# A change to a kernel

A Trainium2 kernel in Tile for eight cores. Each change is traced through the code before it is run; then its result is given, and at the end why.

## The inputs

From the reference program:

~~~python
kernel_name = 'mk_seq_preln_d1_jaxref_r4_aba6a8'
~~~

The reference program's inputs, by name, type and shape, before any split over the cores:

~~~text
L0_attn_x: bfloat16 [8, 1024, 256]
L0_attn_gamma: bfloat16 [256]
L0_attn_Wq: bfloat16 [256, 1024]
L0_attn_Wkv: bfloat16 [256, 2048]
L0_attn_W_bilinear: bfloat16 [16, 64, 64]
L0_attn_Wo: bfloat16 [1024, 256]
L0_ffn_ln1_g: bfloat16 [256]
L0_ffn_ln1_b: bfloat16 [256]
L0_ffn_w1: bfloat16 [1024, 256]
L0_ffn_b1: bfloat16 [1024]
L0_ffn_ln2_g: bfloat16 [1024]
L0_ffn_ln2_b: bfloat16 [1024]
L0_ffn_w2: bfloat16 [256, 1024]
L0_ffn_b2: bfloat16 [256]
~~~

## The kernel

This version passes the check below.

~~~python
import numpy as np
import concourse.bass as bass
import concourse.tile as tile
from concourse import mybir
FP32 = mybir.dt.float32
FP16 = mybir.dt.float16
BF16 = mybir.dt.bfloat16
ACT = mybir.ActivationFunctionType
ALU = mybir.AluOpType
AX = mybir.AxisListType
N = 1024
DIM = 256
NT = 8
NP = 8
EPS = 1e-5
def input_shard_spec():
    return {"L0_attn_x": (("core_a", "core_b", "hbm"), None, None)}
def _tables():
    d = 64
    theta = (1.0 / np.float32(10000.0) ** (np.arange(0, d, 2, dtype=np.float32) / np.float32(d))).astype(np.float32)
    fr = np.arange(N, dtype=np.float32)[:, None] * theta[None, :]
    emb = np.concatenate([fr, fr], axis=-1).astype(np.float32)
    c, s = np.cos(emb).T, np.sin(emb).T
    idx = np.arange(64)
    sgn = np.where(idx % 2 == 0, -1.0, 1.0)[:, None]
    cos2 = np.concatenate([c, c], 0)
    sin_signed = np.concatenate([s * sgn] * 2, 0)
    sin_partner = np.concatenate([s[idx ^ 1] * -sgn] * 2, 0)
    perm = (np.arange(128)[None, :] * 8 + np.arange(8)[:, None]).reshape(-1)
    tab = np.stack([cos2, sin_signed, sin_partner], 1)[:, :, perm].astype(np.float16)
    return tab
def kernel(tc, ins, outs):
    nc = tc.nc
    I = {k[3:]: v[tuple(slice(None) for _ in v.shape)] for k, v in ins.items()}
    out = outs[0]
    tab_np = _tables()
    tab_d = nc.inline_tensor(tab_np, name="rope_tab")
    eye_d = nc.inline_tensor(np.eye(128, dtype=np.float16), name="eye16")
    from contextlib import ExitStack
    with ExitStack() as st:
        cp = st.enter_context(tc.sbuf_pool(name="const", bufs=1))
        wp = st.enter_context(tc.sbuf_pool(name="work", bufs=2))
        dp = st.enter_context(tc.tile_pool(name="dram", bufs=1, space=bass.MemoryType.DRAM))
        psS = st.enter_context(tc.psum_pool(name="psS", bufs=3))
        psM = st.enter_context(tc.psum_pool(name="psM", bufs=2))
        evacs = []
        def late(f, *a, **k):
            evacs.append(lambda: f(*a, **k))
        def flush():
            for f in evacs:
                f()
            evacs.clear()
        qlive = set()
        held = [0]
        used = [0]
        def mtile(shape, dt=FP32):
            return psM.tile(shape, dt, name="m", tag="m")
        ET = mybir.EngineType
        st.enter_context(tc.manual_schedule(engines={ET.PE, ET.DVE, ET.Activation, ET.Pool, ET.SP}))
        x_sb = cp.tile([128, NT, DIM], BF16, name="x_sb")
        xv = I["attn_x"][0].rearrange("(p t) d -> p t d", p=128)
        wq = cp.tile([128, 2, 1024], BF16, name="wq")
        wkv = cp.tile([128, 2, 2048], BF16, name="wkv")
        wkv_v = I["attn_Wkv"].rearrange("(c p) n -> p c n", p=128)
        ident = cp.tile([128, 128], FP16, name="ident")
        identb = cp.tile([128, 128], BF16, name="identb")
        vecs = cp.tile([128, 6, 2], BF16, name="vecs")
        tab = cp.tile([128, 3, 1024], FP16, name="tab")
        bd = cp.tile([128, NP, 128], BF16, name="bd")
        bdp = cp.tile([128, NP, 128], BF16, name="bdp")
        wo = cp.tile([128, 8, DIM], BF16, name="wo")
        b1f = cp.tile([128, 8], FP32, name="b1f")
        hv = cp.tile([128, 3, 8], BF16, name="hv")
        b2bc = cp.tile([128, DIM], BF16, name="b2bc")
        wt = wp.tile([128, 2, 8, DIM], BF16, name="g", tag="g", bufs=1)
        wz = wp.tile([128, 2, 8, DIM], BF16, name="gq", tag="gq", bufs=1)
        w1t = wt[:, 0].rearrange("p a b -> p (a b)")
        w2t = wt[:, 1].rearrange("p a b -> p (a b)")
        neg = wz[:, 0].rearrange("p a b -> p (a b)")
        nc.sync.dma_start(out=x_sb[:, 0:4], in_=xv[:, 0:4])
        nc.scalar.dma_start(out=x_sb[:, 4:8], in_=xv[:, 4:8])
        nc.gpsimd.dma_start(out=ident[:], in_=eye_d[:, :])
        nc.vector.memset(bd[:], 0.0)
        nc.vector.memset(bdp[:], 0.0)
        nc.gpsimd.dma_start(out=vecs[:, 0, :], in_=I["attn_gamma"].rearrange("(c p) -> p c", p=128), allow_slow_non_contiguous=True)
        nc.sync.dma_start(out=wkv[:, :, 0:1024], in_=wkv_v[:, :, 0:1024])
        nc.scalar.dma_start(out=wq[:], in_=I["attn_Wq"].rearrange("(c p) n -> p c n", p=128))
        nc.sync.dma_start(out=tab[:], in_=tab_d[:, :, :])
        W = I["attn_W_bilinear"]
        for par in range(2):
            o = 64 * par
            wv_ = W[par::2].rearrange("q d e -> d q e")
            (nc.sync if par else nc.scalar).dma_start(out=bd[o:o + 64, :, o:o + 64], in_=wv_)
            (nc.sync if par else nc.scalar).dma_start(out=bdp[o:o + 64:2, :, o:o + 64], in_=wv_[1::2])
            (nc.sync if par else nc.scalar).dma_start(out=bdp[o + 1:o + 64:2, :, o:o + 64], in_=wv_[0::2])
        def late_loads():
            nc.sync.dma_start_transpose(out=w1t.rearrange("p (a b) -> p a b", a=2), in_=I["ffn_w1"])
            nc.sync.dma_start_transpose(out=wt[:, 1], in_=I["ffn_w2"])
        def late_loads2():
            nc.gpsimd.dma_start(out=wkv[:, :, 1024:2048], in_=wkv_v[:, :, 1024:2048])
            nc.gpsimd.dma_start(out=hv[:, 1, :], in_=I["ffn_ln2_g"].rearrange("(c p) -> p c", p=128), allow_slow_non_contiguous=True)
            nc.gpsimd.dma_start(out=hv[:, 2, :], in_=I["ffn_ln2_b"].rearrange("(c p) -> p c", p=128), allow_slow_non_contiguous=True)
            nc.gpsimd.dma_start(out=vecs[:, 1, :], in_=I["ffn_ln1_g"].rearrange("(c p) -> p c", p=128), allow_slow_non_contiguous=True)
            nc.gpsimd.dma_start(out=vecs[:, 2, :], in_=I["ffn_ln1_b"].rearrange("(c p) -> p c", p=128), allow_slow_non_contiguous=True)
            nc.gpsimd.dma_start(out=hv[:, 0, :], in_=I["ffn_b1"].rearrange("(c p) -> p c", p=128), allow_slow_non_contiguous=True)
            nc.gpsimd.dma_start(out=b2bc[:], in_=I["ffn_b2"].partition_broadcast(128))
            nc.gpsimd.dma_start(out=wo[:], in_=I["attn_Wo"].rearrange("(c p) n -> p c n", p=128))
        st6 = cp.tile([128, NT, 6], FP32, name="st6")
        mv = cp.tile([128, NT, 2], FP32, name="mv")
        rr = cp.tile([128, NT], FP32, name="rr")
        xnT = cp.tile([128, 2, N], FP16, name="xnT")
        xh = cp.tile([128, NT, DIM], FP16, name="xh")
        gam = cp.tile([128, 2], FP32, name="gam")
        nc.gpsimd.tensor_copy(out=identb[:], in_=ident[:])
        mhalf = cp.tile([128, NT], FP32, name="mhalf")
        nc.gpsimd.memset(mhalf[:], -0.5)
        nc.gpsimd.tensor_copy(out=gam[:], in_=vecs[:, 0, :])
        def double_rstd(r, var, n):
            nc.gpsimd.tensor_scalar(out=r, in0=var, scalar1=1.0 + EPS, scalar2=EPS * EPS, op0=ALU.mult, op1=ALU.add)
            nc.gpsimd.tensor_tensor(out=r, in0=r, in1=mhalf[:, 0:n], op=ALU.pow)
        for h in range(2):
            for t in range(4 * h, 4 * h + 4):
                nc.vector.bn_stats(out=st6[:, t, :], in_=x_sb[:, t, :])
                nc.vector.bn_aggr(out=mv[:, t, :], in_=st6[:, t, :])
            double_rstd(rr[:, 4 * h:4 * h + 4], mv[:, 4 * h:4 * h + 4, 1], 4)
        for h in range(2):
            for t in range(4 * h, 4 * h + 4):
                nc.vector.tensor_scalar(out=xh[:, t, :], in0=x_sb[:, t, :], scalar1=mv[:, t, 0:1],
                                        scalar2=rr[:, t:t + 1], op0=ALU.subtract, op1=ALU.mult)
            for c in range(2):
                pt = mtile([128, 512], FP16)
                for i in range(4):
                    t = 4 * h + i
                    nc.tensor.transpose(out=pt[:, i * 128:(i + 1) * 128], in_=xh[:, t, c * 128:(c + 1) * 128], identity=ident[:])
                if c == 0:
                    nc.vector.tensor_scalar(out=xnT[:, c, h * 512:(h + 1) * 512], in0=pt[:], scalar1=gam[:, c:c + 1], scalar2=None, op0=ALU.mult)
                else:
                    nc.scalar.activation(out=xnT[:, c, h * 512:(h + 1) * 512], in_=pt[:], func=ACT.Copy, scale=gam[:, c:c + 1])
        kt = cp.tile([128, NP, N], FP16, name="kt")
        va = cp.tile([128, NT, 16, 65], FP16, name="va")
        qt = cp.tile([128, NP, 512], FP16, name="qt")
        nc.gpsimd.memset(va[:, :, :, 64:65], 1.0)
        def g_k(p):
            kraw = wp.tile([128, N], FP16, name="kraw")
            for j in range(2):
                while held[0] or used[0]:
                    yield
                ps = mtile([128, 512])
                used[0] = 1
                for c in range(2):
                    nc.tensor.matmul(ps[:], wkv[:, c, p * 128:(p + 1) * 128], xnT[:, c, j * 512:(j + 1) * 512], start=c == 0, stop=c == 1)
                late(nc.scalar.copy, out=kraw[:, j * 512:(j + 1) * 512], in_=ps[:])
                yield
            kc = wp.tile([128, N], FP16, name="kc")
            ks = wp.tile([128, N], FP16, name="ks")
            for j in range(2):
                s = slice(j * 512, (j + 1) * 512)
                e = nc.vector if p == 0 else nc.gpsimd
                e.tensor_tensor(out=kc[:, s], in0=kraw[:, s], in1=tab[:, 0, s], op=ALU.mult)
                e.tensor_tensor(out=ks[:, s], in0=kraw[:, s], in1=tab[:, 2, s], op=ALU.mult)
            yield
            yield
            yield
            for j in range(2):
                while held[0] or used[0]:
                    yield
                ps = mtile([128, 512])
                used[0] = 1
                nc.tensor.matmul(ps[:], bd[:, p, :], kc[:, j * 512:(j + 1) * 512], start=True, stop=False)
                nc.tensor.matmul(ps[:], bdp[:, p, :], ks[:, j * 512:(j + 1) * 512], start=False, stop=True)
                if j == 0 and p > 0:
                    late(nc.scalar.mul, out=kt[:, p, j * 512:(j + 1) * 512], in_=ps[:], mul=0.125)
                else:
                    late(nc.vector.tensor_scalar, out=kt[:, p, j * 512:(j + 1) * 512], in0=ps[:], scalar1=0.125, scalar2=None, op0=ALU.mult)
                yield
        def g_v(p):
            for tb in range(2):
                while held[0] or used[0]:
                    yield
                ps = mtile([128, 4, 128])
                used[0] = 1
                for i in range(4):
                    t = tb * 4 + i
                    for c in range(2):
                        nc.tensor.matmul(ps[:, i, :], xnT[:, c, t * 128:(t + 1) * 128],
                                         wkv[:, c, 1024 + p * 128:1024 + (p + 1) * 128], start=c == 0, stop=c == 1)
                late(nc.scalar.copy, out=va[:, tb * 4:(tb + 1) * 4, 2 * p:2 * p + 2, 0:64],
                     in_=ps[:].rearrange("p i (h d) -> p i h d", h=2))
                yield
        def g_q(p, half):
            o = half * 512
            while held[0] or used[0] or len(qlive) >= 3:
                yield
            qlive.add((p, half))
            ps = mtile([128, 512])
            used[0] = 1
            for c in range(2):
                nc.tensor.matmul(ps[:], wq[:, c, p * 128:(p + 1) * 128], xnT[:, c, o:o + 512], start=c == 0, stop=c == 1)
            qraw = wp.tile([128, 512], FP16, name="qraw", bufs=3)
            late(nc.scalar.copy, out=qraw[:], in_=ps[:])
            yield
            qsw = wp.tile([128, 512], FP16, name="qsw", bufs=3)
            nc.sync.dma_start(out=qsw[0:128:2, :], in_=qraw[1:128:2, :])
            nc.sync.dma_start(out=qsw[1:128:2, :], in_=qraw[0:128:2, :])
            qa = wp.tile([128, 512], FP16, name="qa", bufs=3)
            eq = nc.vector if (p, half) == (0, 0) else nc.gpsimd
            eq.tensor_tensor(out=qa[:], in0=qraw[:], in1=tab[:, 0, o:o + 512], op=ALU.mult)
            yield
            yield
            yield
            yield
            yield
            qb = wp.tile([128, 512], FP16, name="qb")
            eq.tensor_tensor(out=qb[:], in0=qsw[:], in1=tab[:, 1, o:o + 512], op=ALU.mult)
            qlive.discard((p, half))
            eq.tensor_tensor(out=qt[:, p, :], in0=qa[:], in1=qb[:], op=ALU.add)
            yield
        w1q = cp.tile([128, 2, 1024], BF16, name="w1q")
        gp = cp.tile([128, 8, 256], FP16, name="gp")
        g1s = cp.tile([128, 2, 2], FP32, name="g1s")
        dbc = cp.tile([128, DIM], FP32, name="dbc")
        sc = cp.tile([128, 8], FP32, name="sc")
        ones_bf = cp.tile([128, 1], BF16, name="ones_bf")
        ones16c = cp.tile([128, 1], FP16, name="ones16c")
        onesf = wp.tile([128, 256], FP32, name="onesf", tag="x1")
        ones16 = cp.tile([128, 128], FP16, name="ones16")
        ab = cp.tile([128, 2], FP32, name="ab")
        mn = cp.tile([128, 2], FP32, name="mn")
        g2f = cp.tile([128, 8, 1], FP32, name="g2f")
        def g_prep():
            nc.gpsimd.memset(ones_bf[:], 1.0 / 1024)
            nc.gpsimd.memset(ones16c[:], 1.0 / 1024)
            nc.gpsimd.memset(onesf[:], 1.0)
            nc.gpsimd.memset(ones16[:], 1.0 / 1024)
            nc.gpsimd.tensor_copy(out=b1f[:], in_=hv[:, 0, :])
            nc.gpsimd.tensor_copy(out=g2f[:, :, 0], in_=hv[:, 1, :])
            bb = wp.tile([128, 8, 128], BF16, name="bb", tag="aT")
            nc.gpsimd.tensor_copy(out=bb[:], in_=hv[:, 2, :].unsqueeze(2).to_broadcast([128, 8, 128]))
            while held[0] or used[0]:
                yield
            pm = mtile([128, 2])
            used[0] = 1
            held[0] = 1
            nc.tensor.matmul(pm[:], onesf[:, 0:128], ab[:], start=True, stop=True)
            yield
            nc.vector.tensor_scalar(out=mn[:], in0=pm[:], scalar1=1.0 / (1024 * 256), scalar2=EPS, op0=ALU.mult, op1=ALU.max)
            held[0] = 0
            nc.vector.reciprocal(out=sc[:, 0:2], in_=mn[:])
            nc.vector.reciprocal(out=sc[:, 2:4], in_=sc[:, 0:2])
            yield
            nc.gpsimd.tensor_scalar(out=sc[:, 4:5], in0=sc[:, 1:2], scalar1=sc[:, 1:2], scalar2=-1.0, op0=ALU.mult, op1=ALU.mult)
            nc.gpsimd.tensor_scalar(out=sc[:, 5:6], in0=sc[:, 4:5], scalar1=-EPS, scalar2=None, op0=ALU.mult)
            nc.gpsimd.tensor_scalar(out=g1s[:, 0, :], in0=vecs[:, 1, :], scalar1=sc[:, 2:3], scalar2=None, op0=ALU.mult)
            nc.gpsimd.tensor_scalar(out=g1s[:, 1, :], in0=vecs[:, 2, :], scalar1=sc[:, 2:3], scalar2=None, op0=ALU.mult)
            for src, dst, k in ((w2t, wz[:, 1].rearrange("p a b -> p (a b)"), 1),
                                (w1t, w1q[:].rearrange("p a b -> p (a b)"), 0)):
                nc.vector.tensor_scalar(out=neg, in0=src, scalar1=sc[:, k:k + 1], scalar2=-0.5, op0=ALU.mult, op1=ALU.is_lt)
                yield
                nc.vector.tensor_scalar(out=dst, in0=src, scalar1=sc[:, k:k + 1], scalar2=0.5, op0=ALU.mult, op1=ALU.is_gt)
                yield
                nc.vector.tensor_tensor(out=dst, in0=dst, in1=neg, op=ALU.subtract)
                yield
            w2q = wz[:, 1]
            g2 = xh
            for c in range(8):
                nc.vector.tensor_scalar(out=g2[:, c, :], in0=w2q[:, c, :], scalar1=g2f[:, c, :], scalar2=None, op0=ALU.mult)
                if c % 4 == 3:
                    yield
            yield
            while held[0] or used[0]:
                yield
            pc = mtile([128, DIM])
            used[0] = 1
            held[0] = 1
            for c in range(8):
                nc.tensor.matmul(pc[:], ones16[:], g2[:, c, :], start=c == 0, stop=c == 7)
            yield
            csum = wp.tile([128, DIM], FP16, name="csum", tag="qraw", bufs=3)
            nc.vector.tensor_copy(out=csum[:], in_=pc[:])
            held[0] = 0
            yield
            for c in range(8):
                nc.vector.tensor_tensor(out=gp[:, c, 0:DIM], in0=g2[:, c, :], in1=csum[:], op=ALU.subtract)
                if c % 2 == 1:
                    yield
            while held[0] or used[0]:
                yield
            pd = mtile([128, DIM])
            used[0] = 1
            held[0] = 1
            for c in range(8):
                nc.tensor.matmul(pd[:], bb[:, c, :], w2q[:, c, :], start=c == 0, stop=c == 7)
            yield
            nc.vector.scalar_tensor_tensor(out=dbc[:], in0=pd[:], scalar=sc[:, 3:4], in1=b2bc[:], op0=ALU.mult, op1=ALU.add)
            held[0] = 0
            yield
        SENDS = ((0, 4), (4, 6), (6, 7), (7, 8))
        every = [dp.tile([8, 128, t1 - t0, DIM], BF16, name=f"every{t0}") for t0, t1 in SENDS]
        obuf = cp.tile([128, NT, DIM], BF16, name="obuf")
        x1d = {}
        posted = set()
        out_ready = set()
        normed = set()
        def g_post(t, attn, hslot, hTt):
            aT = wp.tile([128, 8, 128], FP16, name="aT", tag="aT")
            nc.sync.dma_start_transpose(out=aT[:], in_=attn)
            yield
            yield
            yield
            yield
            while held[0] or used[0]:
                yield
            py = mtile([128, DIM])
            held[0] = 1
            used[0] = 1
            for c in range(8):
                nc.tensor.matmul(py[:], aT[:, c, :], wo[:, c, :], start=c == 0, stop=False)
            nc.tensor.matmul(py[:], identb[:], x_sb[:, t, :], start=False, stop=True)
            yield
            x1 = wp.tile([128, DIM], FP32, name="x1")
            late(nc.scalar.copy, out=x1[:], in_=py[:])
            held[0] = 0
            yield
            s6 = wp.tile([128, 6], FP32, name="s6")
            m2 = wp.tile([128, 2], FP32, name="m2")
            r2 = wp.tile([128, 2], FP32, name="r2")
            nc.vector.bn_stats(out=s6[:], in_=x1[:])
            nc.vector.bn_aggr(out=m2[:], in_=s6[:])
            double_rstd(r2[:, 0:1], m2[:, 1:2], 1)
            nc.gpsimd.tensor_scalar(out=r2[:, 1:2], in0=m2[:, 0:1], scalar1=r2[:, 0:1], scalar2=-1.0, op0=ALU.mult, op1=ALU.mult)
            yield
            xd = wp.tile([128, DIM], FP32, name="xd", bufs=5)
            nc.gpsimd.tensor_tensor(out=xd[:], in0=x1[:], in1=dbc[:], op=ALU.add)
            x1d[t] = xd
            yield
            xh1 = wp.tile([128, DIM], FP16, name="xh1")
            late(nc.scalar.activation, out=xh1[:], in_=x1[:], func=ACT.Identity, scale=r2[:, 0:1], bias=r2[:, 1:2])
            yield
            while held[0] or used[0]:
                yield
            pt = mtile([128, 2, 128], FP16)
            used[0] = 1
            for c in range(2):
                nc.tensor.transpose(out=pt[:, c, :], in_=xh1[:, c * 128:(c + 1) * 128], identity=ident[:])
            for c in range(2):
                o = hTt[:, c, hslot * 128:(hslot + 1) * 128]
                late(nc.scalar.activation, out=o, in_=pt[:, c, :], func=ACT.Identity,
                     scale=g1s[:, 0, c:c + 1], bias=g1s[:, 1, c:c + 1])
            posted.add(t)
            yield
        def up1(o, hTs, hc):
            for c in range(2):
                nc.tensor.matmul(o, w1q[:, c, hc * 128:(hc + 1) * 128], hTs[:, c], start=c == 0, stop=c == 1)
        bursts = []
        def g_ffn(tiles, hTt):
            n = 128 * len(tiles)
            while not posted.issuperset(tiles):
                yield
            g = wp.tile([128, 8, 512], FP16, name="g", tag="g", bufs=1)
            gq = wp.tile([128, 8, 512], BF16, name="gq", tag="gq", bufs=1)
            def burst():
                S = psS.tile([128, N], FP32, name="S", tag="S")
                for hc in range(8):
                    o = S[:, (hc % 2) * 512:(hc % 2) * 512 + n]
                    up1(o, hTt[:, :, 0:n], hc)
                    nc.scalar.activation(out=g[:, hc, 0:n], in_=o, func=ACT.Gelu, bias=b1f[:, hc:hc + 1])
                    nc.gpsimd.tensor_tensor(out=gq[:, hc, 0:n], in0=g[:, hc, 0:n], in1=g[:, hc, 0:n], op=ALU.mult)
            bursts.append(burst)
            for _ in range(3 + len(tiles)):
                yield
            for i, t in enumerate(tiles):
                s = slice(i * 128, (i + 1) * 128)
                while held[0] or used[0]:
                    yield
                pq = mtile([128, 2])
                held[0] = 1
                used[0] = 1
                for hc in range(8):
                    nc.tensor.matmul(pq[:, 0:1], g[:, hc, s], ones16c[:], start=hc == 0, stop=hc == 7)
                for hc in range(8):
                    nc.tensor.matmul(pq[:, 1:2], gq[:, hc, s], ones_bf[:], start=hc == 0, stop=hc == 7)
                yield
                q = wp.tile([128, 4], FP32, name="q4")
                nc.scalar.copy(out=q[:, 0:2], in_=pq[:])
                held[0] = 0
                nc.gpsimd.tensor_tensor(out=q[:, 2:3], in0=q[:, 0:1], in1=q[:, 0:1], op=ALU.mult)
                nc.gpsimd.tensor_tensor(out=q[:, 2:3], in0=q[:, 2:3], in1=q[:, 1:2], op=ALU.subtract)
                nc.gpsimd.tensor_scalar(out=q[:, 1:2], in0=q[:, 2:3], scalar1=sc[:, 4:5], scalar2=sc[:, 5:6], op0=ALU.mult, op1=ALU.add)
                nc.gpsimd.tensor_tensor(out=q[:, 3:4], in0=q[:, 1:2], in1=mhalf[:, 0:1], op=ALU.pow)
                while held[0] or used[0]:
                    yield
                po = mtile([128, 256])
                held[0] = 1
                used[0] = 1
                for hc in range(8):
                    nc.tensor.matmul(po[:], g[:, hc, s], gp[:, hc, :], start=hc == 0, stop=hc == 7)
                yield
                nc.vector.scalar_tensor_tensor(out=obuf[:, t, :], in0=po[:], scalar=q[:, 3:4], in1=x1d[t][:], op0=ALU.mult, op1=ALU.add)
                held[0] = 0
                out_ready.add(t)
                yield
        attA = cp.tile([128, 4, 1024], FP16, name="attA")
        attn = {t: cp.tile([128, 1024], FP16, name=f"attn{t}") for t in range(4, 6)}
        for t in range(4):
            attn[t] = attA[:, t]
        attn[6], attn[7] = attA[:, 0], attA[:, 1]
        hA = cp.tile([128, 2, 512], FP16, name="hA")
        hB = cp.tile([128, 2, 512], FP16, name="hB")
        units = [(p, t) for p in range(NP) for t in range(4)] + [(p, t) for t in range(4, 8) for p in range(NP)]
        LAG = 5
        starts = {}
        deadline = {}
        def at(slot, gen, due=None):
            starts.setdefault(slot, []).append(gen)
            deadline[gen] = slot if due is None else due
        gk = {p: g_k(p) for p in range(NP)}
        gq_ = {(p, h): g_q(p, h) for p in range(NP) for h in range(2)}
        gv = {p: g_v(p) for p in range(NP)}
        for p in range(NP):
            b = 8 * p
            at(max(b - 18, 0), gk[p], b - 4)
            at(max(b - 20, 0), gq_[p, 0], b - 6)
            at(max(b - 6, 0), gv[p], b + 6)
            at(36 + 4 * p, gq_[p, 1], 40 + 4 * p)
        at(10, g_prep(), 0)
        for i in range(4):
            at(2 * LAG + 4 * ((28 + i) // 2 + 1) + 1 + 2 * (i % 2), g_post(i, attn[i][:] if i >= 4 else attn[i], i, hA))
        at(86, g_ffn([0, 1, 2, 3], hA))
        for i in range(4, 6):
            at(2 * LAG + 4 * (4 * i + 4) + 1, g_post(i, attn[i][:], i - 4, hB))
        Pt, PTs, Ss, Os = {}, {}, {}, {}
        def finish(g):
            if g in active:
                active.remove(g)
            used[0] = 0
            flush()
            for _ in g:
                flush()
                used[0] = 0
            flush()
        def qk(s):
            p, t = units[s // 2]
            if s % 2 == 0:
                finish(gk[p])
                finish(gq_[p, t // 4])
            par, tl = s % 2, t % 4
            r = slice(64 * par, 64 * par + 64)
            S = psS.tile([128, N], FP32, name="S", tag="S")
            Ss[s] = S
            for j in range(2):
                nc.tensor.matmul(S[:, j * 512:(j + 1) * 512], qt[r, p, tl * 128:(tl + 1) * 128],
                                 kt[r, p, j * 512:(j + 1) * 512], start=True, stop=True)
        nms = {}
        def soft_max(s):
            nm = nms[s] = wp.tile([128, 1], FP32, name="nm", bufs=6)
            nc.vector.tensor_reduce(out=nm[:], in_=Ss[s][:], axis=AX.X, op=ALU.max, negate=True)
        def soft_exp(s):
            u, par = s // 2, s % 2
            if par == 0:
                Pt[u] = wp.tile([128, 2, N], FP16, name="P", tag="P", bufs=3)
            P, S = Pt[u], Ss.pop(s)
            nc.scalar.activation(out=P[:, par, :], in_=S[:], func=ACT.Exp, bias=nms.pop(s)[:, 0:1])
            if u == 63:
                if par == 0:
                    PTs[u] = wp.tile([128, 16, 128], FP16, name="PT", tag="PT", bufs=6)
                nc.sync.dma_start_transpose(out=PTs[u][:, 8 * par:8 * par + 8, :], in_=P[:, par, :])
            elif par == 1:
                PTs[u] = wp.tile([128, 16, 128], FP16, name="PT", tag="PT", bufs=6)
                nc.sync.dma_start_transpose(out=PTs[u][:], in_=P[:].rearrange("p a n -> p (a n)"))
        def pv(s):
            u, par = s // 2, s % 2
            p, t = units[u]
            if par == 0 and u % 2 == 0:
                Os[u // 2] = mtile([128, 2, 2, 65])
            PT, O = PTs[u], Os[u // 2]
            for c in range(8):
                nc.tensor.matmul(O[:, u % 2, par, :], PT[:, par * 8 + c, :], va[:, c, 2 * p + par, :], start=c == 0, stop=c == 7)
            if par == 1:
                PTs.pop(u)
        rcs = {}
        def norm_r(w):
            rcs[w] = wp.tile([128, 2, 2, 1], FP32, name="rc", bufs=3)
            nc.vector.reciprocal(out=rcs[w][:], in_=Os[w][:, :, :, 64:65])
        def norm_m(w):
            O = Os.pop(w)
            rc = rcs.pop(w)
            (p, t), (p2, t2) = units[2 * w], units[2 * w + 1]
            if t == t2:
                nc.vector.tensor_tensor(out=attn[t][:, p * 128:(p + 2) * 128].rearrange("p (a h d) -> p a h d", a=2, h=2),
                                        in0=O[:, :, :, 0:64], in1=rc[:].to_broadcast([128, 2, 2, 64]), op=ALU.mult)
            else:
                nc.vector.tensor_tensor(out=attA[:, t:t + 2, p * 128:(p + 1) * 128].rearrange("p a (h d) -> p a h d", h=2),
                                        in0=O[:, :, :, 0:64], in1=rc[:].to_broadcast([128, 2, 2, 64]), op=ALU.mult)
            for v in (2 * w, 2 * w + 1):
                normed.add(units[v])
        active = []
        k0, q0 = gk[0], gq_[0, 0]
        def step(g):
            used[0] = 0
            next(g)
            flush()
        step(q0)
        step(k0)
        step(k0)
        step(k0)
        step(q0)
        late_loads()
        late_loads2()
        step(k0)
        step(k0)
        step(k0)
        step(k0)
        junk = wz[:, 1].rearrange("p a b -> p (a b)")
        for _ in range(5):
            step(q0)
        for k in range(2):
            nc.scalar.activation(out=junk, in_=wt[:, k].rearrange("p a b -> p (a b)"), func=ACT.Abs, accum_out=ab[:, k:k + 1])
        finish(q0)
        finish(k0)
        qk(0)
        qk(1)
        for g, n in ((gq_[1, 0], 1), (gk[1], 3), (gq_[1, 0], 1)):
            for _ in range(n):
                step(g)
        active.extend((gq_[1, 0], gk[1]))
        def slot(s):
            used[0] = 0
            w = (s - 2 * LAG) // 4 - 1
            due = (s - 2 * LAG) % 4 == 0 and w >= 0
            soft_max(s)
            if due:
                norm_r(w)
                norm_m(w)
            if s + 2 < 128:
                qk(s + 2)
            if 0 <= s - 2 * LAG < 128:
                pv(s - 2 * LAG)
            active.extend(g for g in starts.pop(s, []) if g not in active)
            for g in sorted(active, key=lambda g: deadline.get(g, 0)):
                try:
                    next(g)
                except StopIteration:
                    active.remove(g)
            soft_exp(s)
            flush()
            while bursts:
                bursts.pop(0)()
        ov = out.rearrange("b (p t) d -> b p t d", p=128)
        is0 = nc.sync.partition_id() == 0
        groups = [list(range(8))]
        def send(cc, sem, k):
            t0, t1 = SENDS[k]
            e = every[k]
            inc = cc.remote_dma_broadcast_einops(e[:].rearrange("r p t d -> r p (t d)"), obuf[:, t0:t1, :].rearrange("p t d -> p (t d)"),
                                                 remote_sem=sem, repeat="R p f -> S R p f")
            cc.wait_inc(sem, inc, acquire=[e[:]])
        def store(k, r=slice(0, 8)):
            t0, t1 = SENDS[k]
            nc.sync.dma_start(out=ov[r, :, t0:t1, :], in_=every[k][r], cond=is0)
        storesA = list(range(8))
        def g_storeA():
            while storesA:
                r = storesA.pop()
                store(0, slice(r, r + 1))
                yield
                yield
        ffn45 = g_ffn([4, 5], hB)
        for s in range(128):
            if s >= 112 and ffn45 is not None and posted.issuperset((4, 5)):
                with tc.collective(replica_groups=groups, shared_outs=[every[0][:]], sems=1) as cc:
                    send(cc, cc.sems[0], 0)
                active.append(ffn45)
                ffn45 = None
                gst = g_storeA()
                at(s + 4, gst)
            slot(s)
        assert ffn45 is None and not starts
        active.remove(gst)
        for g in list(active):
            finish(g)
        for r in storesA:
            store(0, slice(r, r + 1))
        def post_ln(t, py):
            x1 = wp.tile([128, DIM], FP32, name="x1")
            nc.vector.tensor_tensor(out=x1[:], in0=py, in1=x_sb[:, t, :], op=ALU.add)
            s6 = wp.tile([128, 6], FP32, name="s6")
            m2 = wp.tile([128, 2], FP32, name="m2")
            r2 = wp.tile([128, 1], FP32, name="r2")
            nc.vector.bn_stats(out=s6[:], in_=x1[:])
            nc.vector.bn_aggr(out=m2[:], in_=s6[:])
            double_rstd(r2[:], m2[:, 1:2], 1)
            return x1, m2, r2
        def post_xh(t, x1, m2, r2):
            xh1 = wp.tile([128, DIM], FP16, name="xh1")
            nc.vector.tensor_scalar(out=xh1[:], in0=x1[:], scalar1=m2[:, 0:1], scalar2=r2[:], op0=ALU.subtract, op1=ALU.mult)
            pt = mtile([128, 2, 128], FP16)
            for c in range(2):
                nc.tensor.transpose(out=pt[:, c, :], in_=xh1[:, c * 128:(c + 1) * 128], identity=ident[:])
            o = hB[:, :, (t - 4) * 128:(t - 3) * 128]
            nc.vector.tensor_scalar(out=o[:, 0], in0=pt[:, 0, :], scalar1=g1s[:, 0, 0:1], scalar2=g1s[:, 1, 0:1], op0=ALU.mult, op1=ALU.add)
            nc.scalar.activation(out=o[:, 1], in_=pt[:, 1, :], func=ACT.Identity, scale=g1s[:, 0, 1:2], bias=g1s[:, 1, 1:2])
        def post_xd(t, x1):
            xd = wp.tile([128, DIM], FP32, name="xd", bufs=5)
            nc.vector.tensor_tensor(out=xd[:], in0=x1[:], in1=dbc[:], op=ALU.add)
            x1d[t] = xd
        gt = wp.tile([128, 8, 512], FP16, name="g", tag="g", bufs=1)
        gqt = wp.tile([128, 8, 512], BF16, name="gq", tag="gq", bufs=1)
        def ffn_up(t):
            i = t - 6
            gs = slice(i * 128, (i + 1) * 128)
            S = psS.tile([128, N], FP32, name="S", tag="S")
            for hc in range(8):
                o = S[:, (hc % 2) * 512 + (hc // 2) * 128:(hc % 2) * 512 + (hc // 2 + 1) * 128]
                up1(o, hB[:, :, (t - 4) * 128:(t - 3) * 128], hc)
                nc.scalar.activation(out=gt[:, hc, gs], in_=o, func=ACT.Gelu, bias=b1f[:, hc:hc + 1])
            for h in range(2):
                nc.vector.tensor_tensor(out=gqt[:, 4 * h:4 * h + 4, gs], in0=gt[:, 4 * h:4 * h + 4, gs], in1=gt[:, 4 * h:4 * h + 4, gs], op=ALU.mult)
        def ffn_down(t):
            i = t - 6
            gs = slice(i * 128, (i + 1) * 128)
            W = psS.tile([128, N], FP32, name="S", tag="S")
            pq, po = W[:, 0:2], W[:, 512:768]
            for hc in range(8):
                nc.tensor.matmul(pq[:, 0:1], gt[:, hc, gs], ones16c[:], start=hc == 0, stop=hc == 7)
            for hc in range(8):
                nc.tensor.matmul(pq[:, 1:2], gqt[:, hc, gs], ones_bf[:], start=hc == 0, stop=hc == 7)
            for hc in range(8):
                nc.tensor.matmul(po, gt[:, hc, gs], gp[:, hc, :], start=hc == 0, stop=hc == 7)
            return pq, po
        def ffn_scale(pq):
            q = wp.tile([128, 4], FP32, name="q4")
            nc.vector.tensor_copy(out=q[:, 0:2], in_=pq)
            nc.vector.scalar_tensor_tensor(out=q[:, 2:3], in0=q[:, 0:1], scalar=q[:, 0:1], in1=q[:, 1:2], op0=ALU.mult, op1=ALU.subtract)
            nc.vector.tensor_scalar(out=q[:, 1:2], in0=q[:, 2:3], scalar1=sc[:, 4:5], scalar2=sc[:, 5:6], op0=ALU.mult, op1=ALU.add)
            nc.gpsimd.tensor_tensor(out=q[:, 3:4], in0=q[:, 1:2], in1=mhalf[:, 0:1], op=ALU.pow)
            return q
        def ffn_out(t, po, q):
            nc.vector.scalar_tensor_tensor(out=obuf[:, t, :], in0=po, scalar=q[:, 3:4], in1=x1d[t][:], op0=ALU.mult, op1=ALU.add)
        aT6 = wp.tile([128, 8, 128], FP16, name="aT", tag="aT")
        nc.scalar.activation(out=sc[:, 6:7], in_=sc[:, 0:1], func=ACT.Gelu)
        def norm(w):
            norm_r(w)
            norm_m(w)
        for v in range(128 - 2 * LAG, 126):
            w = (v // 2) // 2
            if v % 4 == 0 and v > 128 - 2 * LAG and w - 1 in Os:
                norm(w - 1)
            pv(v)
            if v == 121:
                pt6 = psS.tile([128, N], FP32, name="S", tag="S")[:, 0:512].bitcast(FP16).rearrange("p (c n) -> p c n", c=8)
                for c in range(8):
                    nc.tensor.transpose(out=pt6[:, c, :], in_=attn[6][:, c * 128:(c + 1) * 128], identity=ident[:])
                nc.scalar.copy(out=aT6[:], in_=pt6)
            if v == 123:
                py6 = psS.tile([128, N], FP32, name="S", tag="S")[:, 0:DIM]
                for c in range(8):
                    nc.tensor.matmul(py6, aT6[:, c, :], wo[:, c, :], start=c == 0, stop=c == 7)
                ln6 = post_ln(6, py6)
        aT7 = wp.tile([128, 8, 128], FP16, name="aT", tag="aT")
        pt7 = mtile([128, 8, 128], FP16)
        for c in range(6):
            nc.tensor.transpose(out=pt7[:, c, :], in_=attn[7][:, c * 128:(c + 1) * 128], identity=ident[:])
        nc.scalar.copy(out=aT7[:, 0:6, :], in_=pt7[:, 0:6, :])
        pv(126)
        pv(127)
        norm(31)
        py7 = psS.tile([128, N], FP32, name="S", tag="S")[:, 0:DIM]
        for c in range(6):
            nc.tensor.matmul(py7, aT7[:, c, :], wo[:, c, :], start=c == 0, stop=False)
        pt8 = mtile([128, 2, 128], FP16)
        for c in range(2):
            nc.tensor.transpose(out=pt8[:, c, :], in_=attn[7][:, 768 + c * 128:896 + c * 128], identity=ident[:])
        nc.vector.tensor_copy(out=aT7[:, 6:8, :], in_=pt8[:])
        post_xh(6, *ln6)
        for c in range(6, 8):
            nc.tensor.matmul(py7, aT7[:, c, :], wo[:, c, :], start=False, stop=c == 7)
        ln7 = post_ln(7, py7)
        ffn_up(6)
        post_xd(6, ln6[0])
        cc_ctx = tc.collective(replica_groups=groups, shared_outs=[e[:] for e in every[1:]], sems=3)
        with cc_ctx as cc:
            send(cc, cc.sems[0], 1)
            store(1)
            pq6, po6 = ffn_down(6)
            q6 = ffn_scale(pq6)
            post_xh(7, *ln7)
            post_xd(7, ln7[0])
            ffn_out(6, po6, q6)
            send(cc, cc.sems[1], 2)
            store(2)
            ffn_up(7)
            pq7, po7 = ffn_down(7)
            q7 = ffn_scale(pq7)
            ffn_out(7, po7, q7)
            send(cc, cc.sems[2], 3)
            store(3)
~~~

## The check

Each version is built for the chip and then run in the instruction-level simulator with its race detector on. The run must end, and the outputs must be finite and agree with the reference within bounds. A version can fail by a data race, a semaphore race, a deadlock, NaN or inf, wrong values, a read of memory that it has not written, or a refusal by the build. The simulator fills memory that was never written with NaN and refuses most reads of bytes that still belong to an earlier tile. Tile gives a tile its slot at its first write; tiles of one tag take their slots in the order in which the code first writes them, while other ready work may be reordered; a deadlock over slots is found when the kernel is built. The race detector takes semaphore waits and drains, with what follows from them, as order. Queue order serves between TensorE's matmuls and transposes, except in the row-tile case below; on another engine it does not order a compute instruction's write after an earlier compute instruction's read, whatever the distance. It also counts as data races, when nothing orders them, two engines on one PSUM bank and 32-partition quadrant, reads included; two matmuls from different row tiles of one tiling mode into one bank and quadrant; and two Pool instructions in which different Q7 cores both read or both write the same 16 partitions, the cores being counted from each operand's start partition. A wait on an engine's compute instruction covers its earlier compute instructions. Most reads of SBUF or PSUM bytes last written under another tensor's name are refused, padding included.

## Change 1, to the kernel above

~~~diff
--- before.py
+++ after.py
@@ -531,10 +531,11 @@
             if due:
                 norm_r(w)
                 norm_m(w)
+            flush()
+            if 0 <= s - 2 * LAG < 128:
+                pv(s - 2 * LAG)
             if s + 2 < 128:
                 qk(s + 2)
-            if 0 <= s - 2 * LAG < 128:
-                pv(s - 2 * LAG)
             active.extend(g for g in starts.pop(s, []) if g not in active)
             for g in sorted(active, key=lambda g: deadline.get(g, 0)):
                 try:
@@ -542,7 +543,6 @@
                 except StopIteration:
                     active.remove(g)
             soft_exp(s)
-            flush()
             while bursts:
                 bursts.pop(0)()
         ov = out.rearrange("b (p t) d -> b p t d", p=128)
@@ -574,6 +574,7 @@
                 gst = g_storeA()
                 at(s + 4, gst)
             slot(s)
+        flush()
         assert ffn45 is None and not starts
         active.remove(gst)
         for g in list(active):
~~~

### Trace

1. Hunk by hunk.
 - Hunk 1: in `slot(s)`, `flush()` now follows `norm_m(w)`. `pv(s - 2 * LAG)` moves ahead of `qk(s + 2)`. This touches the tag "m" tiles of `psM` (bufs=2), the "S" tiles of `psS` (bufs=3), and every destination written through `late`.
 - Hunk 2: the `flush()` between `soft_exp(s)` and the `bursts` loop goes.
 - Hunk 3: one `flush()` follows the 128 slots.
 - No shape, pool or semaphore is changed.

2. New life of a deferred evacuation: a generator stepped in slot s calls `late(...)`. The instruction is emitted in slot s+1, before `pv`, `qk` and the generators. Any consumer emitted in slot s after the generators therefore precedes it in the code.

3. Do generators read their own late results in time? In `g_k`, `late(nc.scalar.copy, out=kraw...)` is followed by `yield`, and the reads into `kc` come a slot later, behind the new flush. `g_q` reads `qraw` after a yield. In `g_post`, `x1` is registered, then a yield, then `bn_stats`; `xh1` is registered, then a yield, then the transposes. All of these are written before they are read. `finish` and `step` call `flush()` themselves, so the `kt` and `qt` that `qk` reads are complete.

4. Is `va` complete for the moved `pv`? At s=10, `pv(0)` reads `va` for p=0. `gv[0]` starts in slot 0 and its last late copy comes from an earlier slot, so the flush ahead of `pv` emits it. For p=3, `gv` starts at 18 and `pv` begins at slot 34. Moving `pv` ahead of the generators changes nothing, as they were behind it before too.

5. Can the two "m" slots lock? At a due slot such as 14, `norm_r(0)` and `norm_m(0)` are emitted, then the evacuations, then `pv(4)` first-writes a new O. Old accessors precede new writers. The tight case is `g_post`: it sets `held[0] = 0` in the slot that registers the copy of `py`, so another generator may write a tile there while O and `py` live. The PE then waits for the ACT copy. ACT has only `soft_exp(s)` in front of it, whose S came from an earlier `qk`. No cycle there, unless a burst falls in that slot; step 7 finds which slot that is.

6. The `psS` order: at slot s, `qk(s+2)` takes the third buffer with S(s) and S(s+1) live, and exp(s) is emitted later without needing `pv`. The swap with `pv` only reorders PE work, and `pv(s-10)` needs a PT from about ten slots back. At the end, slot 127's pending entries meet hunk 3's `flush()`.

7. What does the burst read? `burst` calls `up1(o, hTt[:, :, 0:n], hc)` with n=512, so it reads all of `hA`. Columns 384:512 are written only by `g_post(3, ...)`, through `late(nc.scalar.activation, out=o, in_=pt[:, c, :] ...)`, followed at once by `posted.add(t)`.
 Start slots: for i=3, 10 + 4*((31)//2+1) + 1 + 2 = 77; for i=2, 75; `g_ffn` starts at 86.
 Steps of `g_post(3)` without contention: 77 to 80 the four yields, 81 `py`, 82 the copy, 83 statistics, 84 `xd`, 85 `xh1`, 86 the transposes with `posted.add(3)`. Contention only delays this. So posting happens in some slot s ≥ 86.

8. Does `g_ffn` see it in that same slot? Generators run sorted by deadline: 77 for `g_post(3)`, 86 for `g_ffn`. `g_post` is stepped first, so `while not posted.issuperset(tiles)` falls through in the same slot, and `bursts.append(burst)` runs. The slot then does `soft_exp(s)` and `while bursts: bursts.pop(0)()`. The removed `flush()` stood exactly between. The two activations into `hA[:, c, 384:512]` are still in `evacs` when the burst's matmuls are emitted.

9. Consequence: the eight `up1` pairs read those columns with no earlier write in the code. The later activations become writes after a read, which Tile orders behind the matmuls. `hA` is a bufs=1 constant tile with no earlier write there, so the bytes are never-written memory, NaN in the simulator. As for step 5's cycle, no other `py` is pending here: tile 4 starts at 91.

10. Second burst: `ffn45` becomes active only after `posted.issuperset((4, 5))` holds before `slot(s)`. That slot's early flush writes `hB` first, so this one is sound.

11. Forecast: the first FFN burst reads the last quarter of `hA` before it is written, on every schedule. This should be met as a read of unwritten memory; the same fault would otherwise show as NaN in the Gelu results. No earlier race or deadlock was found.

Verdict before the run: it reads memory that it has not written, or goes out of bounds (chance of passing: 3 in 100).

### Result

The version read memory that it had not written, or went out of bounds.

~~~text
concourse.bass_interp.WorkerFailure: Worker process crashed during simulation: 1 (exit code 1), 2 (exit code 1), 3 (exit code 1), 4 (exit code 1), 5 (exit code 1), 6 (exit code 1), 7 (exit code 1), 8 (exit code 1)
Worker 1 raised RuntimeError: Attempt to read data for sbuf tensor hA_226 (id: 47) accessed memory that's partially uninitialized
(The other workers' errors are in this exception's `raised`, and on stderr.)
~~~

## Trying a fix

Steps 7 to 9 found this fault: `hA_226` in the message is the tile `hA`, and its uninitialized part is columns 384:512. The deferred activations must precede `burst` in the code. The deletion in `slot` set it off; a flush only when a burst is queued keeps the deferral elsewhere.

~~~diff
--- before.py
+++ after.py
@@ -544,4 +544,6 @@
                     active.remove(g)
             soft_exp(s)
+            if bursts:
+                flush()
             while bursts:
                 bursts.pop(0)()
~~~

The pending activations into `hA` are now emitted before the burst's matmuls, which gain their write-before-read dependencies. A pending PSUM evacuation also cannot land behind the burst's Gelu work. Pool sizes stay unchanged. The remaining risk is an "m" slot cycle or an early read hidden by the first fault; later DVE evacuations follow `norm_m`, whose `pv` inputs come earlier, so this weighs little. Chance of passing: 91 in 100.

The patched version passed the check.

The pass confirms that emitting the pending writes before the burst removes the unwritten read; the patched version was not run on a chip. The patch cures the fault. It gives up the deferral in the two slots that run a burst, for every pending evacuation and not just those into `hA`. Step 10 finds `hB` already written before the second burst, so that one does not need the flush. The code shows no other place to mend.

## Why change 1 failed

A reader depends on a write only if the write comes earlier in the code, and `posted.add(t)` says that the transposed tile is registered, not emitted. The slot-end `flush()` had closed that gap before any burst ran.

A chip would be harmed, by the code (not run there): the matmuls come first, Tile keeps the later writes behind them, and the up-projection consumes whatever those bytes hold.

The trace in hindsight. Steps 7 to 9 decided it, and they hold. The start slots recount as 77 (10 + 64 + 1 + 2), 75 for tile 2 and 91 for tile 4.

Slot 86 is the contention-free figure. Counting the posts alone, `g_post(0)` takes `used` in slot 81 and `g_post(1)` in 82, which pushes tile 3's `py` to 83 and its posting to 88. Step 7's "Contention only delays this" covers that.

Step 4 asserted, without counting, that the last `va` copy of `gv[0]` is early enough. The patched version passing supports that, in the build and the simulator. It also supports step 5's finding of no cycle in slots without a burst. In a burst slot it flushes first, so its pass says nothing of the cycle that step 5 feared there.

To carry over. When a flush of deferred writes moves later, check each flag set beside a deferred write: whatever the flag releases may now be emitted before the write itself.
